# A change to a kernel

A Trainium2 kernel in Tile for eight cores. Each change is traced through the code before it is run; then its result is given, and at the end why.

## The inputs

From the reference program:

~~~python
kernel_name = 'mk_macaron_d1_jaxref_r8_f62fdc'
~~~

The reference program's inputs, by name, type and shape, before any split over the cores:

~~~text
L0_attn_hidden_states: bfloat16 [8, 512, 128]
L0_attn_W_in: bfloat16 [128, 256]
L0_attn_W_xproj: bfloat16 [128, 40]
L0_attn_W_dt: bfloat16 [8, 128]
L0_attn_b_dt: bfloat16 [128]
L0_attn_A_log: bfloat16 [128, 16]
L0_attn_D: bfloat16 [128]
L0_attn_W_out: bfloat16 [256, 128]
L0_attn_K_x: bfloat16 [128, 1, 4]
L0_attn_b_x: bfloat16 [128]
L0_attn_K_z: bfloat16 [128, 1, 4]
L0_attn_b_z: bfloat16 [128]
L0_ffn_router_w: bfloat16 [16, 128]
L0_ffn_bias: bfloat16 [16]
L0_ffn_gate_w: bfloat16 [16, 128, 128]
L0_ffn_up_w: bfloat16 [16, 128, 128]
L0_ffn_down_w: bfloat16 [16, 128, 128]
L0_ffn_sh_gate_w: bfloat16 [128, 256]
L0_ffn_sh_up_w: bfloat16 [128, 256]
L0_ffn_sh_down_w: bfloat16 [256, 128]
~~~

## The kernel

This version passes the check below.

~~~python
import numpy as np
from concourse import mybir, bass
from concourse.kernels.custom_comms.mesh import tile_mesh_allgather_device
F32 = mybir.dt.float32
F16 = mybir.dt.float16
BF16 = mybir.dt.bfloat16
I32 = mybir.dt.int32
ACT = mybir.ActivationFunctionType
ALU = mybir.AluOpType
AX = mybir.AxisListType
G8 = [list(range(8))]
P, L, H, NE, GN, W = 128, 512, 256, 16, 4, 258
def input_shard_spec():
    return {"L0_attn_hidden_states": (("core_a", "core_b", "hbm"), None, None)}
def kernel(tc, ins, outs):
    nc = tc.nc
    A = lambda k: ins["L0_attn_" + k]
    Fi = lambda k: ins["L0_ffn_" + k]
    out = outs[0]
    load = nc.scalar.preload_act_table_set
    LNE = "natural_log_exp_and_others"
    act = nc.scalar.activation
    V, Q, E = nc.vector, nc.gpsimd, mybir.EngineType
    with tc.sbuf_pool(name="w", bufs=1) as wp, tc.sbuf_pool(name="s", bufs=1) as sp, tc.sbuf_pool(
        name="r", bufs=2
    ) as rp, tc.psum_pool(name="ps", bufs=1) as pp:
        xin = wp.tile([P, 2, 2, P], BF16, name="xin")
        xv = A("hidden_states")[0].rearrange("(h p j) d -> p h j d", h=2, p=P)
        nc.sync.dma_start(out=xin[:, 0], in_=xv[:, 0])
        nc.scalar.dma_start(out=xin[:, 1], in_=xv[:, 1])
        id32 = wp.tile([P, P], F32, name="id32")
        idd = nc.inline_tensor(np.eye(P, dtype=np.float32), name="idd")
        nc.sync.dma_start(out=id32[:], in_=idd[:, :])
        rw = wp.tile([NE, P], BF16, name="rw")
        nc.scalar.dma_start(out=rw[:], in_=Fi("router_w")[:, :])
        alog = wp.tile([P, 16], BF16, name="alog")
        nc.gpsimd.dma_start(out=alog[:], in_=A("A_log")[:, :])
        biasb = wp.tile([P, NE], BF16, name="biasb")
        nc.gpsimd.dma_start(out=biasb[:], in_=Fi("bias")[:].partition_broadcast(P))
        lt_ = np.zeros((P, 16), np.float32)
        for g_ in range(4):
            lt_[:, g_ * 4 : g_ * 4 + g_] = 1.0
        ltd = nc.inline_tensor(lt_, name="ltd")
        ltm = wp.tile([P, 4, 4], F32, name="ltm")
        nc.gpsimd.dma_start(out=ltm[:].rearrange("p a b -> p (a b)"), in_=ltd[:, :])
        gw = wp.tile([P, NE + 2, P], BF16, name="gw")
        uw = wp.tile([P, NE + 2, P], BF16, name="uw")
        dw = wp.tile([P, NE + 2, P], BF16, name="dw")
        nc.sync.dma_start(out=gw[:, 0:2], in_=Fi("sh_gate_w")[:, :].rearrange("d (s f) -> d s f", s=2))
        nc.sync.dma_start(out=uw[:, 0:2], in_=Fi("sh_up_w")[:, :].rearrange("d (s f) -> d s f", s=2))
        win = wp.tile([P, 256], BF16, name="win")
        for a in range(0, NE, 4):
            if a == 8:
                nc.sync.dma_start(out=win[:], in_=A("W_in")[:, :])
            nc.sync.dma_start(out=gw[:, a + 2 : a + 6], in_=Fi("gate_w")[a : a + 4].rearrange("e d f -> d e f"))
            nc.sync.dma_start(out=uw[:, a + 2 : a + 6], in_=Fi("up_w")[a : a + 4].rearrange("e d f -> d e f"))
        shd = wp.tile([P, 2, P], BF16, name="shd")
        nc.sync.dma_start(out=shd[:], in_=Fi("sh_down_w")[:, :].rearrange("(s f) d -> f s d", s=2))
        for a in range(0, NE, 8):
            nc.sync.dma_start(out=dw[:, a + 2 : a + 10], in_=Fi("down_w")[a : a + 8].rearrange("e d f -> d e f"))
        kb = wp.tile([P, 2, L], BF16, name="kb")
        nc.gpsimd.dma_start(out=kb[:, 0], in_=A("K_x")[:, :, :].rearrange("c o k -> (c o k)").partition_broadcast(P))
        nc.gpsimd.dma_start(out=kb[:, 1], in_=A("K_z")[:, :, :].rearrange("c o k -> (c o k)").partition_broadcast(P))
        wxp = wp.tile([P, 40], BF16, name="wxp")
        nc.sync.dma_start(out=wxp[:], in_=A("W_xproj")[:, :])
        wdt = wp.tile([8, P], BF16, name="wdt")
        nc.sync.dma_start(out=wdt[:], in_=A("W_dt")[:, :])
        wout = wp.tile([P, 2, P], BF16, name="wout")
        nc.sync.dma_start(out=wout[:], in_=A("W_out")[:, :].rearrange("(s c) d -> c s d", s=2))
        xex = wp.tile([2, P], BF16, name="xex")
        nc.sync.dma_start(out=xex[:], in_=A("hidden_states")[0, H : H + 2])
        vecs = wp.tile([P, 4], BF16, name="vecs")
        for i, k in enumerate(["b_x", "b_z", "b_dt", "D"]):
            nc.gpsimd.dma_start(out=vecs[:, i : i + 1], in_=A(k)[:].unsqueeze(1))
        with tc.manual_schedule(engines={E.PE, E.Activation, E.DVE, E.Pool}):
            load(LNE)
            wz = wp.tile([P, L], F16, name="wz")
            V.memset(wz[:], 1.0)
            for _ in range(8):
                jp = pp.tile([P, L], F32, tag="h", bufs=2, name="jp")
                nc.tensor.matmul(jp[:], lhsT=wz[:, 0:P], rhs=wz[:], start=True, stop=True)
            eps = wp.tile([P, 1], F32, name="eps")
            V.memset(eps[:], 1e-5)
            mv1 = wp.tile([P, 3, 2], F32, name="mv1")
            V.memset(mv1[:], 1.0)
            wts = [wp.tile([P, n, NE + 1], F32, name=f"wt{i}") for i, n in enumerate((4, 2, 2))]
            for w_ in wts:
                V.memset(w_[:, :, NE : NE + 1], 1e-20)
            idb = wp.tile([P, P], BF16, name="idb")
            rwT = wp.tile([P, NE], F32, name="rwT")
            biasp = wp.tile([P, NE], F32, name="biasp")
            id16 = wp.tile([P, P], F16, name="id16")
            aneg = wp.tile([P, 16], F32, name="aneg")
            pad = sp.tile([P, L + 4], F16, name="pad")
            Q.memset(pad[:], 0.0)
            db = [sp.tile([P, NE, W], F16, name=f"db{c}") for c in range(2)]
            dA = [sp.tile([P, NE, W], F16, name=f"dA{c}") for c in range(2)]
            for c in range(2):
                Q.memset(db[c][:, :, 0:2], 0.0)
                Q.memset(dA[c][:, :, 0:2], 0.0)
            def weave(gen, fillers, every=1):
                for i, _ in enumerate(gen):
                    if fillers and i % every == 0:
                        fillers.pop(0)()
            def flush(fillers):
                while fillers:
                    fillers.pop(0)()
            def newton(mv, n, rs):
                v = rp.tile([P, n], F32, tag="nv", name="nv")
                t = rp.tile([P, n], F32, tag="nt", name="nt")
                V.tensor_scalar(v[:], mv, 1e-5, None, op0=ALU.add)
                V.tensor_scalar(t[:].bitcast(I32), v[:].bitcast(I32), 1, None, op0=ALU.logical_shift_right)
                yield
                V.tensor_scalar(
                    rs[:].bitcast(I32), t[:].bitcast(I32), -1.0, float(0x5F1FFFF9), op0=ALU.mult, op1=ALU.add
                )
                yield
                for k, m in ((0.703952253, 0.703952253 * 2.38924456), (0.5, 1.5)):
                    V.tensor_mul(t[:], rs[:], rs[:])
                    yield
                    V.scalar_tensor_tensor(t[:], t[:], -k, v[:], op0=ALU.mult, op1=ALU.mult)
                    yield
                    V.scalar_tensor_tensor(rs[:], t[:], m, rs[:], op0=ALU.add, op1=ALU.mult)
                    yield
            def stats(x, st, mv):
                V.bn_stats(st, x)
                V.bn_aggr(mv, st)
            def norm(dst, x, mv, rs):
                V.tensor_scalar(dst, x, mv[:, 0:1], rs, op0=ALU.subtract, op1=ALU.mult)
            def xpose(xn):
                pt = pp.tile([P, H], F32, tag="u", bufs=2, name="pt")
                for j in range(2):
                    nc.tensor.transpose(pt[:, j * P : (j + 1) * P], xn[j], id32[:])
                return pt
            def logits(x32, nt):
                lg = pp.tile([P, nt, NE], F32, tag="misc", bufs=2, name="lg")
                for j in range(nt):
                    nc.tensor.matmul(
                        lg[:, j], lhsT=x32[:, j * P : (j + 1) * P], rhs=rwT[:], start=(j == 0), stop=True,
                        skip_group_check=True,
                    )
                th = sp.tile([P, nt, NE], F32, tag=f"th{nt}", bufs=2, name="th")
                act(th[:], lg[:], ACT.Tanh, scale=0.5)
                return th
            def router(th, nt, c, wi):
                T = lambda shape, nm, dt=F32: sp.tile(shape, dt, tag=f"{nm}{nt}", bufs=2, name=nm)
                s = T([P, nt, NE], "s")
                V.scalar_tensor_tensor(
                    s[:], th[:], 0.5, biasp[:].unsqueeze(1).to_broadcast([P, nt, NE]), op0=ALU.mult, op1=ALU.add
                )
                sc = T([P, nt, NE], "sc")
                V.tensor_scalar(sc[:], th[:], 0.5, 0.5, op0=ALU.mult, op1=ALU.add)
                yield
                s4 = s[:].rearrange("p j (g a b) -> p (j g) a b", a=2, b=2)
                sm = T([P, nt * 4, 2], "sm")
                mx = T([P, nt * 4, 2], "mx")
                V.tensor_tensor(mx[:], s4[:, :, :, 0], s4[:, :, :, 1], op=ALU.max)
                V.tensor_tensor(sm[:], s4[:, :, :, 0], s4[:, :, :, 1], op=ALU.add)
                t1 = T([P, nt * 4], "t1")
                t2 = T([P, nt * 4], "t2")
                V.tensor_tensor(t1[:], mx[:, :, 0], mx[:, :, 1], op=ALU.add)
                V.tensor_tensor(t2[:], sm[:, :, 0], sm[:, :, 1], op=ALU.max)
                yield
                gs = T([P, nt, 4], "gs")
                V.tensor_tensor(gs[:].rearrange("p j g -> p (j g)"), t1[:], t2[:], op=ALU.max)
                yield
                cc = T([P, nt, 4, 2, 4], "cc")
                gj = gs[:].unsqueeze(2).to_broadcast([P, nt, 4, 4])
                gi = gs[:].unsqueeze(3).to_broadcast([P, nt, 4, 4])
                V.tensor_tensor(cc[:, :, :, 1], gj, gi, op=ALU.is_equal)
                V.tensor_tensor(cc[:, :, :, 0], gj, gi, op=ALU.is_gt)
                V.tensor_mul(cc[:, :, :, 1], cc[:, :, :, 1], ltm[:].unsqueeze(1).to_broadcast([P, nt, 4, 4]))
                yield
                rank = T([P, nt * 4], "rank")
                V.tensor_reduce(rank[:], cc[:].rearrange("p j g a h -> p (j g) (a h)"), axis=AX.X, op=ALU.add)
                yield
                ms = T([P, nt, NE], "ms")
                m4 = ms[:].rearrange("p j (g e) -> p (j g) e", e=4)
                V.scalar_tensor_tensor(
                    m4, rank[:].unsqueeze(2).to_broadcast([P, nt * 4, 4]), 1.5,
                    s[:].rearrange("p j (g e) -> p (j g) e", e=4), op0=ALU.is_lt, op1=ALU.mult,
                )
                em1 = T([P, nt * 4], "em1")
                V.tensor_scalar(em1[:], rank[:], 1.5, -1.0, op0=ALU.is_ge, op1=ALU.mult)
                yield
                V.tensor_add(m4, m4, em1[:].unsqueeze(2).to_broadcast([P, nt * 4, 4]))
                yield
                t8 = T([P, nt, 8], "t8")
                for j in range(nt):
                    V.max(t8[:, j], ms[:, j])
                V.memset(t8[:, :, 4:8], -3.0e38)
                yield
                mr = T([P, nt, NE], "mr")
                for j in range(nt):
                    V.match_replace(out=mr[:, j], in_to_replace=t8[:, j], in_values=ms[:, j], imm_value=-1.0e38)
                yield
                wt = wts[wi]
                V.scalar_tensor_tensor(wt[:, 0:nt, 0:NE], mr[:], -1.0e38, sc[:], op0=ALU.is_equal, op1=ALU.mult)
                yield
                den = T([P, nt], "den")
                V.tensor_reduce(den[:], wt[:, 0:nt], axis=AX.X, op=ALU.add)
                yield
                V.reciprocal(den[:], den[:])
                yield
                V.scalar_tensor_tensor(
                    c[:], wt[:, 0:nt, 0:NE], 1.25, den[:].unsqueeze(2).to_broadcast([P, nt, NE]), op0=ALU.mult, op1=ALU.mult
                )
            def c_rows(c, nt):
                ctp = pp.tile([NE, nt * P], F16, tag="misc", bufs=2, name="ctp")
                for j in range(nt):
                    nc.tensor.transpose(ctp[:, j * P : (j + 1) * P], c[:, j], id16[:])
                return ctp
            class Half:
                def __init__(self, xT, off, cb, c=None, j0=0, acc=None):
                    self.xT, self.off, self.cb, self.c, self.j0 = xT, off, cb, c, j0
                    self.h, self.u, self.g, self.a, self.p, self.acc = {}, {}, {}, {}, {}, acc
                def hu(self, q, part=3):
                    if part & 1:
                        self.h[q] = pp.tile([P, 2, H], F32, tag="h", bufs=2, name="hp")
                    if part & 2:
                        self.u[q] = pp.tile([P, 2, H], F32, tag="u", bufs=2, name="up")
                    for t, w in [(self.h[q], gw)] * (part & 1) + ([(self.u[q], uw)] if part & 2 else []):
                        for i in range(2):
                            nc.tensor.matmul(
                                t[:, i], lhsT=w[:, 2 * q + i], rhs=self.xT[:, self.off : self.off + H],
                                start=(i == 0), stop=True, skip_group_check=True,
                            )
                def sil(self, q):
                    self.g[q] = rp.tile([P, 2, H], F16, tag="g", bufs=10, name="g")
                    act(self.g[q][:], self.h[q][:], ACT.Silu)
                def ev(self, q):
                    t = rp.tile([P, 2, H], F16, tag="u16", bufs=9, name="u16")
                    nc.scalar.copy(t[:], self.u[q][:])
                    self.u[q] = t
                def pr(self, q, eng=None):
                    self.a[q] = rp.tile([P, 2, H], F16, tag="a", bufs=16, name="a")
                    (eng or V).tensor_mul(self.a[q][:], self.g[q][:], self.u[q][:])
                def cpe(self, q):
                    self.p[q] = pp.tile([P, 2, H], F32, tag="misc", bufs=2, name="cpe")
                    for i in range(2):
                        for j in range(2):
                            e = 2 * q - 2 + i
                            nc.tensor.matmul(
                                self.p[q][:, i, j * P : (j + 1) * P],
                                lhsT=self.c[:, self.j0 + j, e : e + 1].to_broadcast([P, P]), rhs=id16[:],
                                start=(i + j == 0), stop=True, skip_group_check=True,
                            )
                def cm(self, q, eng=None):
                    a2 = rp.tile([P, 2, H], F16, tag="a2", bufs=8, name="a2")
                    cv = self.p[q][:] if q in self.p else self.cb[:, 2 * q - 2 : 2 * q]
                    (eng or V).tensor_mul(a2[:], self.a[q][:], cv)
                    self.a[q] = a2
                def base(self, ident, res):
                    for j in range(2):
                        nc.tensor.matmul(
                            self.acc[:, j], lhsT=ident, rhs=res[:, j], start=(j == 0), stop=False,
                            skip_group_check=True,
                        )
                def dn(self, q):
                    for i in range(2):
                        for j in range(2):
                            nc.tensor.matmul(
                                self.acc[:, j], lhsT=self.a[q][:, i, j * P : (j + 1) * P], rhs=dw[:, 2 * q + i],
                                start=False, stop=(q == 8 and i == 1), skip_group_check=True,
                            )
            xs = [xin[:, h, j] for h in range(2) for j in range(2)]
            st0 = sp.tile([P, 4, 6], F32, name="st0")
            mv0 = sp.tile([P, 4, 2], F32, name="mv0")
            rs0 = sp.tile([P, 4], F32, name="rs0")
            xn0 = sp.tile([P, 4, P], F32, name="xn0")
            for j in range(4):
                V.bn_stats(st0[:, j], xs[j])
            for j in range(4):
                V.bn_aggr(mv0[:, j], st0[:, j])
            V.tensor_copy(idb[:], id32[:])
            act(rs0[:], mv0[:, :, 1], ACT.Ln, bias=eps[:])
            act(rs0[:], rs0[:], ACT.Exp, scale=-0.5)
            act(aneg[:], alog[:], ACT.Exp)
            load("silu_and_others")
            ps0 = pp.tile([P, NE], BF16, tag="misc", bufs=2, name="ps0")
            nc.tensor.transpose(ps0[:], rw[:], idb[:NE, :NE])
            V.tensor_copy(id16[:], id32[:])
            for j in range(4):
                norm(xn0[:, j], xs[j], mv0[:, j], rs0[:, j : j + 1])
            xT = sp.tile([P, L], F16, tag="xT", bufs=2, name="xT")
            x32 = sp.tile([P, L], F32, name="x32")
            V.tensor_copy(rwT[:], ps0[:])
            for h in range(2):
                pt = xpose([xn0[:, 2 * h], xn0[:, 2 * h + 1]])
                V.tensor_copy(x32[:, h * H : (h + 1) * H], pt[:])
                nc.scalar.copy(xT[:, h * H : (h + 1) * H], pt[:])
            V.tensor_scalar(biasp[:], biasb[:], 0.5, None, op0=ALU.add)
            cb = sp.tile([P, 2, NE, H], F16, tag="cb", name="cb")
            c1 = sp.tile([P, 4, NE], F16, name="c1")
            accA = pp.tile([P, 3, P], F32, tag="acc0", name="accA")
            accB = pp.tile([P, 2, P], F32, tag="acc1", name="accB")
            FA = Half(xT, 0, cb[:, 0], c1, 0, accA)
            FB = Half(xT, H, cb[:, 1], c1, 2, accB)
            FA.hu(0, 1)
            FA.sil(0)
            th = logits(x32, 4)
            FA.hu(0, 2)
            FA.ev(0)
            for q in range(1, 6):
                FA.hu(q)
                FA.sil(q)
                FA.ev(q)
            for _ in router(th, 4, c1, 0):
                pass
            Q.tensor_scalar_mul(aneg[:], aneg[:], -1.0)
            wk = wp.tile([P, 2, 4, P], F16, name="wk")
            for h in range(2):
                for k in range(4):
                    Q.tensor_mul(
                        wk[:, h, k, :], win[:, h * P : (h + 1) * P],
                        kb[:, h].rearrange("p (c k) -> p k c", k=4)[:, k, :],
                    )
            Q.tensor_scalar_mul(dw[:, 0:2], shd[:], 0.5)
            vec = wp.tile([P, 4], F32, name="vec")
            dwo = wp.tile([P, P], F16, name="dwo")
            wxT = wp.tile([8, P], BF16, name="wxT")
            mdt = wp.tile([P, P], F16, name="mdt")
            def fb(q):
                FB.hu(q)
                FB.sil(q)
                if q < 7:
                    FB.ev(q)
            cT = sp.tile([NE, L], F16, name="cT")
            ctp = c_rows(c1, 4)
            FA.cpe(1)
            FA.pr(0)
            V.tensor_copy(cT[:], ctp[:])
            for e in range(6, NE):
                (nc.sync, nc.gpsimd)[e % 2].dma_start(
                    out=cb[:, 0, e], in_=cT[e : e + 1, 0:H].unsqueeze(1).to_broadcast([1, P, H])
                )
            cd = tc.dram_tile([NE, H], F16, name="cd1")
            nc.sync.dma_start(out=cd[:, :], in_=cT[:, H:])
            for e in range(0, NE, 4):
                nc.sync.dma_start(out=cb[:, 1, e : e + 4], in_=cd[e : e + 4, :].partition_broadcast(P))
            FA.hu(6)
            FA.sil(6)
            FA.ev(6)
            FA.pr(1)
            FA.cm(1)
            FA.cpe(2)
            FA.hu(7)
            FA.sil(7)
            FA.pr(2)
            FA.cm(2)
            hx = pp.tile([P, 2, NE + 2, 2], F32, tag="misc", bufs=2, name="hx")
            for i, w in enumerate((gw, uw)):
                for q in range(NE + 2):
                    nc.tensor.matmul(
                        hx[:, i, q], lhsT=w[:, q], rhs=xT[:, H:L:P], start=(i + q == 0), stop=True,
                        skip_group_check=True,
                    )
            FA.pr(7)
            FA.hu(8)
            FA.sil(8)
            gx = sp.tile([P, NE + 2, 2], F16, name="gx")
            ux = sp.tile([P, NE + 2, 2], F16, name="ux")
            ax = sp.tile([P, NE + 2, 2], F16, name="ax")
            act(gx[:], hx[:, 0], ACT.Silu)
            nc.scalar.copy(ux[:], hx[:, 1])
            FA.cpe(3)
            FA.base(idb[:], xin[:, 0])
            nc.tensor.matmul(
                accA[0:2, 2], lhsT=idb[0:2, 0:2], rhs=xex[:], start=False, stop=False, skip_group_check=True
            )
            FA.dn(0)
            FA.dn(1)
            FA.pr(3)
            FA.pr(8)
            fb(0)
            FA.cm(3)
            cxb = pp.tile([P, 2, NE], F32, tag="misc", bufs=2, name="cxb")
            for j in range(2):
                nc.tensor.matmul(
                    cxb[:, j], lhsT=id16[:, 0:1].to_broadcast([P, P]), rhs=c1[:, 2 + j], start=(j == 0), stop=True,
                    skip_group_check=True,
                )
            V.tensor_mul(ax[:], gx[:], ux[:])
            V.tensor_mul(ax[:, 2:], ax[:, 2:], cxb[:].rearrange("p j e -> p e j"))
            FA.dn(2)
            fb(1)
            FA.dn(3)
            for e in range(NE + 2):
                nc.tensor.matmul(
                    accA[0:2, 2], lhsT=ax[:, e], rhs=dw[:, e], start=False, stop=(e == NE + 1),
                    skip_group_check=True,
                )
            FA.pr(4)
            FA.cm(4)
            FA.pr(5)
            FA.cm(5)
            FA.pr(6)
            fb(2)
            FA.dn(4)
            FA.dn(5)
            FA.cm(6)
            FA.cm(7)
            FA.cm(8)
            fb(3)
            FA.dn(6)
            FA.dn(7)
            FA.dn(8)
            fb(4)
            for q in range(2):
                FB.pr(q, Q)
            Q.tensor_copy(vec[:], vecs[:])
            Q.tensor_scalar_mul(dwo[:], wout[:, 0, :], vec[:, 3:4])
            for q in range(2, 5):
                FB.pr(q, Q)
            ps1 = pp.tile([8, P], BF16, tag="misc", bufs=2, name="ps1")
            nc.tensor.transpose(ps1[:], wxp[:, 0:8], idb[:])
            ps2 = pp.tile([P, P], F32, tag="misc", bufs=2, name="ps2")
            fb(5)
            x1 = sp.tile([P, 2, 2, P], F32, name="x1")
            u = sp.tile([P, L], F16, name="u")
            z = sp.tile([P, L], F16, name="z")
            dl = sp.tile([P, L], F32, name="dl")
            du = sp.tile([P, L], F16, name="du")
            st1 = sp.tile([P, 3, 6], F32, name="st1")
            for j in range(2):
                V.bn_stats(st1[:, j], accA[:, j])
            V.bn_stats(st1[0:2, 2], accA[0:2, 2])
            for j in range(2):
                V.bn_aggr(mv1[:, j], st1[:, j])
            V.bn_aggr(mv1[0:2, 2], st1[0:2, 2])
            rs1 = sp.tile([P, 3], F32, name="rs1")
            def w1():
                V.tensor_copy(wxT[:], ps1[:])
                nc.tensor.matmul(ps2[:], lhsT=wxT[:], rhs=wdt[:], start=True, stop=True)
            fl = [w1, lambda: None, lambda: None, lambda: None, lambda: V.tensor_copy(mdt[:], ps2[:])]
            weave(newton(mv1[:, :, 1], 3, rs1), fl)
            fb(6)
            FB.pr(5, Q)
            FB.pr(6, Q)
            FB.base(idb[:], xin[:, 1])
            FB.dn(0)
            fb(7)
            xn1 = sp.tile([P, 3, P], F16, tag="xn1", bufs=2, name="xn1")
            for j in range(2):
                norm(xn1[:, j], accA[:, j], mv1[:, j], rs1[:, j : j + 1])
            norm(xn1[0:2, 2], accA[0:2, 2], mv1[0:2, 2], rs1[0:2, 2:3])
            ptm = pp.tile([P, 3, P], F16, tag="misc", bufs=2, name="ptm")
            for j in range(2):
                nc.tensor.transpose(ptm[:, j], xn1[:, j], id16[:])
            nc.tensor.transpose(ptm[:, 2, 0:2], xn1[0:2, 2], id16[0:2, 0:2])
            V.tensor_copy(pad[:, 1 : 1 + H].rearrange("p (t j) -> p j t", j=2), ptm[:, 0:2])
            V.tensor_copy(pad[:, 1 + H : 3 + H], ptm[:, 2, 0:2])
            FB.pr(7)
            fb(8)
            def conv(h, t0, n):
                cp = pp.tile([P, n], F32, tag="h", bufs=2, name="cp")
                for k in range(4):
                    nc.tensor.matmul(
                        cp[:], lhsT=wk[:, h, k], rhs=pad[:, t0 + k : t0 + k + n], start=(k == 0), stop=(k == 3)
                    )
                return cp
            cu0 = conv(0, 0, H)
            load("gelu_and_others")
            act(u[:, 0:H], cu0[:], ACT.Gelu, bias=vec[:, 0:1])
            load("softplus")
            for q in range(1, 4):
                FB.cm(q)
            FB.pr(8)
            for q in range(4, 6):
                FB.cm(q)
            bcb = [sp.tile([P, 32, H], F16, name=f"bcb{c}") for c in range(2)]
            opsA = pp.tile([P, 2, P], F32, tag="acc0", name="opsA")
            ops = [opsA, None]
            def bc_out(c, bcp):
                bc = rp.tile([32, H], F16, tag="bc", name="bc")
                if c == 0:
                    V.tensor_copy(bc[:], bcp[:])
                else:
                    nc.scalar.copy(bc[:], bcp[:])
                bd = tc.dram_tile([32, H], F16, name=f"bd{c}")
                nc.sync.dma_start(out=bd[:, :], in_=bc[:])
                for n in range((16, 0)[c], (20, 4)[c]):
                    nc.sync.dma_start(out=bcb[c][:, n], in_=bc[n : n + 1, :].unsqueeze(1).to_broadcast([1, P, H]))
                for o in ((16,) if c else ()) + (4, 20, 8, 24, 12, 28):
                    nc.sync.dma_start(out=bcb[c][:, o : o + 4], in_=bd[o : o + 4, :].partition_broadcast(P))
            def proj(c):
                cs = slice(c * H, (c + 1) * H)
                vp = pp.tile([P, H], F32, tag="h", bufs=2, name="vp")
                nc.tensor.matmul(vp[:], lhsT=mdt[:], rhs=u[:, cs], start=True, stop=True)
                if c == 0:
                    bcp = pp.tile([32, H], F32, tag="u", bufs=2, name="bcp")
                    nc.tensor.matmul(bcp[:], lhsT=wxp[:, 8:40], rhs=u[:, cs], start=True, stop=True)
                    bc_out(0, bcp)
                act(dl[:, cs], vp[:], ACT.Softplus, bias=vec[:, 2:3])
                load(LNE)
            def oterm(c, src, w):
                for j in range(2):
                    nc.tensor.matmul(
                        ops[c][:, j], lhsT=src[:, c * H + j : (c + 1) * H : 2], rhs=w, start=False,
                        stop=False, skip_group_check=True,
                    )
            def obase(c):
                for j in range(2):
                    nc.tensor.matmul(
                        ops[c][:, j], lhsT=id32[:], rhs=x1[:, c, j], start=(j == 0), stop=False,
                        skip_group_check=True,
                    )
            def exps(c, lo, hi):
                for n in range(lo, hi):
                    act(dA[c][:, n, 2:], dl[:, c * H : (c + 1) * H], ACT.Exp, scale=aneg[:, n : n + 1])
            V.tensor_copy(x1[:, 0], accA[:, 0:2])
            proj(0)
            bb0 = []
            for n in range(0, 4, 2):
                bp = pp.tile([P, 2, H], F32, tag="misc", bufs=2, name="bp")
                for i in range(2):
                    nc.tensor.matmul(
                        bp[:, i], lhsT=wxp[:, 8 + n + i : 9 + n + i].to_broadcast([P, P]), rhs=u[:, 0:H],
                        start=(i == 0), stop=True, skip_group_check=True,
                    )
                bb0.append(bp)
            obase(0)
            oterm(0, u, dwo[:])
            for q in range(1, 6):
                FB.dn(q)
            for q in range(6, 9):
                FB.cm(q)
                FB.dn(q)
            st2 = sp.tile([P, 2, 6], F32, name="st2")
            mv2 = sp.tile([P, 2, 2], F32, name="mv2")
            rs2 = sp.tile([P, 2], F32, name="rs2")
            def bs(c):
                return slice(c * H, (c + 1) * H)
            def mkdu(c):
                V.tensor_mul(du[:, bs(c)], dl[:, bs(c)], u[:, bs(c)])
            def dbu(c, g):
                n0 = g * GN
                if c == 0 and g == 0:
                    for n in range(0, 4, 2):
                        V.tensor_mul(
                            db[c][:, n : n + 2, 2:], bb0[n // 2][:], du[:, bs(c)].unsqueeze(1).to_broadcast([P, 2, H])
                        )
                    return
                k = 4 if g == 0 else 2
                V.tensor_mul(
                    db[c][:, n0 : n0 + k, 2:], bcb[c][:, n0 : n0 + k],
                    du[:, bs(c)].unsqueeze(1).to_broadcast([P, k, H]),
                )
            def dbq(c, g):
                n0 = g * GN + 2
                Q.tensor_mul(
                    db[c][:, n0 : n0 + 2, 2:], bcb[c][:, n0 : n0 + 2],
                    du[:, bs(c)].unsqueeze(1).to_broadcast([P, 2, H]),
                )
            hh, hc = {}, {}
            fl_ = lambda t: t.rearrange("p n l -> p (n l)")
            def scan(c, g):
                n0 = g * GN
                hh[c, g] = rp.tile([P, GN, W], F16, tag="hh", name="hh")
                V.tensor_tensor_scan(
                    fl_(hh[c, g][:]), fl_(dA[c][:, n0 : n0 + GN]), fl_(db[c][:, n0 : n0 + GN]), 0.0,
                    op0=ALU.mult, op1=ALU.add,
                )
                if c == 0:
                    Q.tensor_copy(db[1][:, n0 : n0 + GN, 1:2], hh[c, g][:, :, W - 1 : W])
            def hcm(c, g):
                n0 = g * GN
                hc[c, g] = rp.tile([P, GN, H], F16, tag="hc", name="hc")
                k = 4 if g == 3 else 2
                V.tensor_mul(hc[c, g][:, 0:k], hh[c, g][:, 0:k, 2:], bcb[c][:, 16 + n0 : 16 + n0 + k])
                if k < 4:
                    Q.tensor_mul(hc[c, g][:, k:4], hh[c, g][:, k:4, 2:], bcb[c][:, 16 + n0 + k : 20 + n0])
            def op(c, g):
                for n in range(GN):
                    for j in range(2):
                        nc.tensor.matmul(
                            ops[c][:, j], lhsT=hc[c, g][:, n, j::2], rhs=wout[:, 0], start=False,
                            stop=(g == 3 and n == 3), skip_group_check=True,
                        )
            mkdu(0)
            dbu(0, 0)
            dbq(0, 1)
            for j in range(2):
                V.bn_stats(st2[:, j], accB[:, j])
            for j in range(2):
                V.bn_aggr(mv2[:, j], st2[:, j])
            exps(0, 0, 6)
            act(rs2[:], mv2[:, :, 1], ACT.Ln, bias=eps[:])
            act(rs2[:], rs2[:], ACT.Exp, scale=-0.5)
            exps(0, 6, 12)
            scan(0, 0)
            xn2 = sp.tile([P, 3, P], F16, tag="xn1", bufs=2, name="xn2")
            for j in range(2):
                norm(xn2[:, j], accB[:, j], mv2[:, j], rs2[:, j : j + 1])
            nc.scalar.copy(x1[:, 1], accB[:])
            exps(0, 12, NE)
            ptm2 = pp.tile([P, 2, P], F16, tag="misc", bufs=2, name="ptm2")
            for j in range(2):
                nc.tensor.transpose(ptm2[:, j], xn2[:, j], id16[:])
            dbu(0, 1)
            hcm(0, 0)
            V.tensor_copy(pad[:, 3 + H : 1 + L].rearrange("p (t j) -> p j t", j=2), ptm2[:, 0:2, 1:P])
            dbq(0, 2)
            cu1 = conv(0, H, H)
            load("gelu_and_others")
            act(u[:, H:L], cu1[:], ACT.Gelu, bias=vec[:, 0:1])
            cz = conv(1, 0, L)
            act(z[:], cz[:], ACT.Gelu, bias=vec[:, 1:2])
            bcp = pp.tile([32, H], F32, tag="u", bufs=2, name="bcp")
            nc.tensor.matmul(bcp[:], lhsT=wxp[:, 8:40], rhs=u[:, H:L], start=True, stop=True)
            bc_out(1, bcp)
            load("softplus")
            scan(0, 1)
            dbu(0, 2)
            hcm(0, 1)
            dbq(0, 3)
            proj(1)
            op(0, 0)
            opsB = pp.tile([P, 2, P], F32, tag="acc1", name="opsB")
            ops[1] = opsB
            obase(1)
            op(0, 1)
            scan(0, 2)
            dbu(0, 3)
            hcm(0, 2)
            op(0, 2)
            oterm(0, z, wout[:, 1])
            oterm(1, u, dwo[:])
            oterm(1, z, wout[:, 1])
            mkdu(1)
            scan(0, 3)
            exps(1, 0, 10)
            dbq(1, 1)
            hcm(0, 3)
            op(0, 3)
            dbu(1, 0)
            x2 = sp.tile([P, 2, 2, P], F32, name="x2")
            xT2 = sp.tile([P, L], F16, tag="xT", bufs=2, name="xT2")
            x322 = sp.tile([P, L], F32, tag="x322", name="x322")
            cb2 = sp.tile([P, NE, H], F16, tag="cb", name="cb2")
            c2 = [sp.tile([P, 2, NE], F16, name=f"c2{c}") for c in range(2)]
            st3 = sp.tile([P, 2, 2, 6], F32, name="st3")
            mv3 = sp.tile([P, 2, 2, 2], F32, name="mv3")
            rs3 = [sp.tile([P, 2], F32, name=f"rs3{c}") for c in range(2)]
            xn3 = sp.tile([P, 2, 2, P], F32, name="xn3")
            GA = Half(xT2, 0, cb2, c2[0], 0)
            GB = Half(xT2, H, None, c2[1], 0)
            def stats3(c):
                for j in range(2):
                    V.bn_stats(st3[:, c, j], ops[c][:, j])
                for j in range(2):
                    V.bn_aggr(mv3[:, c, j], st3[:, c, j])
            def norm3(c):
                for j in range(2):
                    norm(xn3[:, c, j], ops[c][:, j], mv3[:, c, j], rs3[c][:, j : j + 1])
            nop = lambda: None
            def steps(gen, n):
                for _ in range(n):
                    next(gen, None)
            def ga(q, ev=True):
                GA.hu(q)
                GA.sil(q)
                if ev:
                    GA.ev(q)
            def gb(q, ev=True):
                GB.hu(q)
                GB.sil(q)
                if ev:
                    GB.ev(q)
            dbu(1, 1)
            stats3(0)
            scan(1, 0)
            act(rs3[0][:], mv3[:, 0, :, 1], ACT.Ln, bias=eps[:])
            act(rs3[0][:], rs3[0][:], ACT.Exp, scale=-0.5)
            exps(1, 10, NE)
            load("silu_and_others")
            norm3(0)
            ptA = xpose([xn3[:, 0, 0], xn3[:, 0, 1]])
            nc.scalar.copy(xT2[:, 0:H], ptA[:])
            nc.scalar.copy(x322[:, 0:H], ptA[:])
            GA.hu(0, 1)
            GA.sil(0)
            thA = logits(x322[:, 0:H], 2)
            GA.hu(0, 2)
            GA.ev(0)
            hcm(1, 0)
            dbq(1, 2)
            nc.scalar.copy(x2[:, 0], ops[0][:])
            ga(1)
            op(1, 0)
            scan(1, 1)
            dbu(1, 2)
            hcm(1, 1)
            dbq(1, 3)
            ga(2)
            op(1, 1)
            ga(3)
            scan(1, 2)
            ra = router(thA, 2, c2[0], 1)
            steps(ra, 2)
            dbu(1, 3)
            steps(ra, 1)
            hcm(1, 2)
            steps(ra, 2)
            GA.pr(0, Q)
            ga(4)
            op(1, 2)
            ga(5)
            GA.pr(2, Q)
            ga(6)
            scan(1, 3)
            steps(ra, 1)
            hcm(1, 3)
            ga(7)
            op(1, 3)
            ga(8)
            steps(ra, 3)
            GA.pr(1)
            stats3(1)
            nb = newton(mv3[:, 1, :, 1], 2, rs3[1])
            for i in range(9):
                steps(nb, 1)
                steps(ra, 1)
                if i in (5, 7):
                    GA.pr(i - 2)
            steps(ra, 20)
            ctpA = c_rows(c2[0], 2)
            cTA = sp.tile([NE, H], F16, tag="cT2", name="cTA")
            norm3(1)
            GA.pr(4, Q)
            ptB = xpose([xn3[:, 1, 0], xn3[:, 1, 1]])
            V.tensor_copy(cTA[:], ctpA[:])
            V.tensor_copy(x322[:, H:L], ptB[:])
            nc.scalar.copy(xT2[:, H:L], ptB[:])
            cdA = tc.dram_tile([NE, H], F16, name="cd2")
            nc.sync.dma_start(out=cdA[:, :], in_=cTA[:])
            for e in range(4):
                nc.sync.dma_start(out=cb2[:, e], in_=cTA[e : e + 1, :].unsqueeze(1).to_broadcast([1, P, H]))
            for e in range(4, NE, 4):
                nc.sync.dma_start(out=cb2[:, e : e + 4], in_=cdA[e : e + 4, :].partition_broadcast(P))
            GB.hu(0, 1)
            GB.sil(0)
            thB = logits(x322[:, H:L], 2)
            GB.hu(0, 2)
            GB.ev(0)
            gb(1)
            accA2 = pp.tile([P, 2, P], F32, tag="acc0", name="accA2")
            GA.acc = accA2
            gb(2)
            nc.scalar.copy(x2[:, 1], ops[1][:])
            gb(3)
            gb(4)
            GA.pr(6)
            GA.pr(7)
            GA.pr(8)
            for q in range(1, 6):
                GA.cm(q, Q)
            fl = [nop, nop, lambda: GB.pr(0), nop, nop, lambda: GB.pr(1), nop, nop, lambda: GB.pr(2),
                  nop, nop, nop]
            weave(router(thB, 2, c2[1], 2), fl)
            GB.cpe(1)
            GB.cpe(2)
            gb(5)
            accB2 = pp.tile([P, 2, P], F32, tag="acc1", name="accB2")
            GB.acc = accB2
            GB.base(id32[:], x2[:, 1])
            GB.dn(0)
            GA.base(id32[:], x2[:, 0])
            GA.dn(0)
            GA.dn(1)
            GB.pr(3)
            GB.cm(1)
            GA.cm(6)
            gb(6)
            GB.cpe(3)
            GB.cm(2)
            GB.dn(1)
            GB.cpe(4)
            gb(7, False)
            GA.dn(2)
            GA.cm(7)
            GB.pr(4)
            GB.cm(3)
            GB.cpe(5)
            GB.dn(2)
            gb(8, False)
            GA.dn(3)
            GA.cm(8)
            GB.pr(5)
            GB.cm(4)
            GB.cpe(6)
            GB.dn(3)
            GA.dn(4)
            GA.dn(6)
            GA.dn(7)
            GA.dn(8)
            GA.dn(5)
            mine = [sp.tile([P, 2, P], BF16, name=f"mine{c}") for c in range(2)]
            every = [sp.tile([P, 8, 2 * P], BF16, name=f"every{c}") for c in range(2)]
            GB.pr(6)
            GB.cm(5)
            GB.cpe(7)
            GB.dn(4)
            nc.scalar.copy(mine[0][:], accA2[:])
            GB.pr(7)
            GB.cm(6)
            GB.cpe(8)
            GB.dn(5)
            GB.pr(8)
            GB.cm(7)
            GB.dn(6)
            GB.cm(8)
            GB.dn(7)
            GB.dn(8)
            nc.scalar.copy(mine[1][:], accB2[:])
        for c in range(2):
            tile_mesh_allgather_device(
                tc, every[c][:], mine[c][:].rearrange("p j d -> p (j d)"), "R p f -> S p R f", replica_groups=G8,
                stream=c,
            )
            nc.sync.dma_start(
                out=out[:, c * H : (c + 1) * H, :].rearrange("r (p j) d -> p r (j d)", p=P), in_=every[c][:]
            )
~~~

## The check

Each version is built for the chip and then run in the instruction-level simulator with its race detector on. The run must end, and the outputs must be finite and agree with the reference within bounds. A version can fail by a data race, a semaphore race, a deadlock, NaN or inf, wrong values, a read of memory that it has not written, or a refusal by the build. The simulator fills memory that was never written with NaN and refuses most reads of bytes that still belong to an earlier tile. Tile gives a tile its slot at its first write; tiles of one tag take their slots in the order in which the code first writes them, while other ready work may be reordered; a deadlock over slots is found when the kernel is built. The race detector takes semaphore waits and drains, with what follows from them, as order. Queue order serves between TensorE's matmuls and transposes, except in the row-tile case below; on another engine it does not order a compute instruction's write after an earlier compute instruction's read, whatever the distance. It also counts as data races, when nothing orders them, two engines on one PSUM bank and 32-partition quadrant, reads included; two matmuls from different row tiles of one tiling mode into one bank and quadrant; and two Pool instructions in which different Q7 cores both read or both write the same 16 partitions, the cores being counted from each operand's start partition. A wait on an engine's compute instruction covers its earlier compute instructions. Most reads of SBUF or PSUM bytes last written under another tensor's name are refused, padding included.

## Change 1, to the kernel above

~~~diff
--- before.py
+++ after.py
@@ -76,7 +76,7 @@
             load(LNE)
             wz = wp.tile([P, L], F16, name="wz")
             V.memset(wz[:], 1.0)
-            for _ in range(8):
+            for _ in range(6):
                 jp = pp.tile([P, L], F32, tag="h", bufs=2, name="jp")
                 nc.tensor.matmul(jp[:], lhsT=wz[:, 0:P], rhs=wz[:], start=True, stop=True)
             eps = wp.tile([P, 1], F32, name="eps")
@@ -246,7 +246,7 @@
                                 start=(i + j == 0), stop=True, skip_group_check=True,
                             )
                 def cm(self, q, eng=None):
-                    a2 = rp.tile([P, 2, H], F16, tag="a2", bufs=8, name="a2")
+                    a2 = rp.tile([P, 2, H], F16, tag="a2", bufs=16, name="a2")
                     cv = self.p[q][:] if q in self.p else self.cb[:, 2 * q - 2 : 2 * q]
                     (eng or V).tensor_mul(a2[:], self.a[q][:], cv)
                     self.a[q] = a2
@@ -280,11 +280,11 @@
             ps0 = pp.tile([P, NE], BF16, tag="misc", bufs=2, name="ps0")
             nc.tensor.transpose(ps0[:], rw[:], idb[:NE, :NE])
             V.tensor_copy(id16[:], id32[:])
+            V.tensor_copy(rwT[:], ps0[:])
             for j in range(4):
                 norm(xn0[:, j], xs[j], mv0[:, j], rs0[:, j : j + 1])
             xT = sp.tile([P, L], F16, tag="xT", bufs=2, name="xT")
             x32 = sp.tile([P, L], F32, name="x32")
-            V.tensor_copy(rwT[:], ps0[:])
             for h in range(2):
                 pt = xpose([xn0[:, 2 * h], xn0[:, 2 * h + 1]])
                 V.tensor_copy(x32[:, h * H : (h + 1) * H], pt[:])
@@ -296,10 +296,9 @@
             accB = pp.tile([P, 2, P], F32, tag="acc1", name="accB")
             FA = Half(xT, 0, cb[:, 0], c1, 0, accA)
             FB = Half(xT, H, cb[:, 1], c1, 2, accB)
-            FA.hu(0, 1)
+            th = logits(x32, 4)
+            FA.hu(0)
             FA.sil(0)
-            th = logits(x32, 4)
-            FA.hu(0, 2)
             FA.ev(0)
             for q in range(1, 6):
                 FA.hu(q)
@@ -329,6 +328,7 @@
             ctp = c_rows(c1, 4)
             FA.cpe(1)
             FA.pr(0)
+            FA.pr(1)
             V.tensor_copy(cT[:], ctp[:])
             for e in range(6, NE):
                 (nc.sync, nc.gpsimd)[e % 2].dma_start(
@@ -341,12 +341,12 @@
             FA.hu(6)
             FA.sil(6)
             FA.ev(6)
-            FA.pr(1)
+            FA.pr(2)
             FA.cm(1)
             FA.cpe(2)
             FA.hu(7)
             FA.sil(7)
-            FA.pr(2)
+            FA.pr(3)
             FA.cm(2)
             hx = pp.tile([P, 2, NE + 2, 2], F32, tag="misc", bufs=2, name="hx")
             for i, w in enumerate((gw, uw)):
@@ -364,15 +364,14 @@
             act(gx[:], hx[:, 0], ACT.Silu)
             nc.scalar.copy(ux[:], hx[:, 1])
             FA.cpe(3)
+            fb(0)
             FA.base(idb[:], xin[:, 0])
             nc.tensor.matmul(
                 accA[0:2, 2], lhsT=idb[0:2, 0:2], rhs=xex[:], start=False, stop=False, skip_group_check=True
             )
             FA.dn(0)
             FA.dn(1)
-            FA.pr(3)
             FA.pr(8)
-            fb(0)
             FA.cm(3)
             cxb = pp.tile([P, 2, NE], F32, tag="misc", bufs=2, name="cxb")
             for j in range(2):
@@ -380,27 +379,27 @@
                     cxb[:, j], lhsT=id16[:, 0:1].to_broadcast([P, P]), rhs=c1[:, 2 + j], start=(j == 0), stop=True,
                     skip_group_check=True,
                 )
+            FA.pr(4)
             V.tensor_mul(ax[:], gx[:], ux[:])
-            V.tensor_mul(ax[:, 2:], ax[:, 2:], cxb[:].rearrange("p j e -> p e j"))
             FA.dn(2)
             fb(1)
             FA.dn(3)
+            FA.pr(5)
+            V.tensor_mul(ax[:, 2:], ax[:, 2:], cxb[:].rearrange("p j e -> p e j"))
+            FA.cm(4)
+            FA.pr(6)
+            FA.cm(5)
+            fb(2)
+            FA.dn(4)
             for e in range(NE + 2):
                 nc.tensor.matmul(
                     accA[0:2, 2], lhsT=ax[:, e], rhs=dw[:, e], start=False, stop=(e == NE + 1),
                     skip_group_check=True,
                 )
-            FA.pr(4)
-            FA.cm(4)
-            FA.pr(5)
-            FA.cm(5)
-            FA.pr(6)
-            fb(2)
-            FA.dn(4)
+            FA.cm(7)
+            FA.cm(6)
+            FA.cm(8)
             FA.dn(5)
-            FA.cm(6)
-            FA.cm(7)
-            FA.cm(8)
             fb(3)
             FA.dn(6)
             FA.dn(7)
@@ -440,6 +439,7 @@
             FB.base(idb[:], xin[:, 1])
             FB.dn(0)
             fb(7)
+            fb(8)
             xn1 = sp.tile([P, 3, P], F16, tag="xn1", bufs=2, name="xn1")
             for j in range(2):
                 norm(xn1[:, j], accA[:, j], mv1[:, j], rs1[:, j : j + 1])
@@ -451,7 +451,6 @@
             V.tensor_copy(pad[:, 1 : 1 + H].rearrange("p (t j) -> p j t", j=2), ptm[:, 0:2])
             V.tensor_copy(pad[:, 1 + H : 3 + H], ptm[:, 2, 0:2])
             FB.pr(7)
-            fb(8)
             def conv(h, t0, n):
                 cp = pp.tile([P, n], F32, tag="h", bufs=2, name="cp")
                 for k in range(4):
@@ -465,6 +464,8 @@
             load("softplus")
             for q in range(1, 4):
                 FB.cm(q)
+                if q < 3:
+                    FB.dn(q)
             FB.pr(8)
             for q in range(4, 6):
                 FB.cm(q)
@@ -519,13 +520,13 @@
                         start=(i == 0), stop=True, skip_group_check=True,
                     )
                 bb0.append(bp)
-            obase(0)
-            oterm(0, u, dwo[:])
-            for q in range(1, 6):
+            for q in range(3, 6):
                 FB.dn(q)
             for q in range(6, 9):
                 FB.cm(q)
                 FB.dn(q)
+            obase(0)
+            oterm(0, u, dwo[:])
             st2 = sp.tile([P, 2, 6], F32, name="st2")
             mv2 = sp.tile([P, 2, 2], F32, name="mv2")
             rs2 = sp.tile([P, 2], F32, name="rs2")
@@ -715,21 +716,22 @@
             op(1, 3)
             ga(8)
             steps(ra, 3)
-            GA.pr(1)
             stats3(1)
             nb = newton(mv3[:, 1, :, 1], 2, rs3[1])
             for i in range(9):
                 steps(nb, 1)
                 steps(ra, 1)
                 if i in (5, 7):
-                    GA.pr(i - 2)
+                    GA.pr(i - 4)
             steps(ra, 20)
             ctpA = c_rows(c2[0], 2)
             cTA = sp.tile([NE, H], F16, tag="cT2", name="cTA")
+            nc.scalar.copy(cTA[:], ctpA[:])
             norm3(1)
             GA.pr(4, Q)
+            GA.pr(5, Q)
+            GA.pr(6, Q)
             ptB = xpose([xn3[:, 1, 0], xn3[:, 1, 1]])
-            V.tensor_copy(cTA[:], ctpA[:])
             V.tensor_copy(x322[:, H:L], ptB[:])
             nc.scalar.copy(xT2[:, H:L], ptB[:])
             cdA = tc.dram_tile([NE, H], F16, name="cd2")
@@ -738,11 +740,8 @@
                 nc.sync.dma_start(out=cb2[:, e], in_=cTA[e : e + 1, :].unsqueeze(1).to_broadcast([1, P, H]))
             for e in range(4, NE, 4):
                 nc.sync.dma_start(out=cb2[:, e : e + 4], in_=cdA[e : e + 4, :].partition_broadcast(P))
-            GB.hu(0, 1)
-            GB.sil(0)
             thB = logits(x322[:, H:L], 2)
-            GB.hu(0, 2)
-            GB.ev(0)
+            gb(0)
             gb(1)
             accA2 = pp.tile([P, 2, P], F32, tag="acc0", name="accA2")
             GA.acc = accA2
@@ -750,10 +749,9 @@
             nc.scalar.copy(x2[:, 1], ops[1][:])
             gb(3)
             gb(4)
-            GA.pr(6)
             GA.pr(7)
             GA.pr(8)
-            for q in range(1, 6):
+            for q in range(1, 9):
                 GA.cm(q, Q)
             fl = [nop, nop, lambda: GB.pr(0), nop, nop, lambda: GB.pr(1), nop, nop, lambda: GB.pr(2),
                   nop, nop, nop]
@@ -765,50 +763,47 @@
             GB.acc = accB2
             GB.base(id32[:], x2[:, 1])
             GB.dn(0)
+            GB.pr(3)
+            GB.cm(1)
+            GB.cpe(3)
+            gb(6)
+            GB.pr(4)
+            GB.cm(2)
+            GB.cpe(4)
+            GB.dn(1)
             GA.base(id32[:], x2[:, 0])
             GA.dn(0)
             GA.dn(1)
-            GB.pr(3)
-            GB.cm(1)
-            GA.cm(6)
-            gb(6)
-            GB.cpe(3)
-            GB.cm(2)
-            GB.dn(1)
-            GB.cpe(4)
             gb(7, False)
-            GA.dn(2)
-            GA.cm(7)
-            GB.pr(4)
             GB.cm(3)
             GB.cpe(5)
             GB.dn(2)
-            gb(8, False)
-            GA.dn(3)
-            GA.cm(8)
+            GA.dn(2)
             GB.pr(5)
             GB.cm(4)
+            gb(8, False)
+            GB.dn(3)
             GB.cpe(6)
-            GB.dn(3)
+            GA.dn(3)
+            GB.pr(6)
+            GB.cm(5)
+            GB.dn(4)
             GA.dn(4)
+            GB.cpe(7)
+            GB.pr(7)
+            GB.cm(6)
+            GB.dn(5)
+            GB.cpe(8)
+            GA.dn(5)
             GA.dn(6)
             GA.dn(7)
             GA.dn(8)
-            GA.dn(5)
-            mine = [sp.tile([P, 2, P], BF16, name=f"mine{c}") for c in range(2)]
-            every = [sp.tile([P, 8, 2 * P], BF16, name=f"every{c}") for c in range(2)]
-            GB.pr(6)
-            GB.cm(5)
-            GB.cpe(7)
-            GB.dn(4)
-            nc.scalar.copy(mine[0][:], accA2[:])
-            GB.pr(7)
-            GB.cm(6)
-            GB.cpe(8)
-            GB.dn(5)
             GB.pr(8)
             GB.cm(7)
             GB.dn(6)
+            mine = [sp.tile([P, 2, P], BF16, name=f"mine{c}") for c in range(2)]
+            every = [sp.tile([P, 8, 2 * P], BF16, name=f"every{c}") for c in range(2)]
+            nc.scalar.copy(mine[0][:], accA2[:])
             GB.cm(8)
             GB.dn(7)
             GB.dn(8)
~~~

### Trace

1. The diff, in order.
   - Warm-up loop 8 to 6 (tag `h`).
   - `a2` bufs 8 to 16.
   - `rwT` copy ahead of the first norms (`ps0`, `misc`).
   - `logits` ahead of a whole `FA.hu(0)`.
   - FA: `pr(1..6)`, `fb(0)`, the `ax` product and its 18 matmuls, `cm(6..8)` and `dn(5)` move.
   - `fb(8)` ahead of the `xn1` norms.
   - `FB.dn(1)`, `FB.dn(2)` into the `cm` loop; `obase(0)`, `oterm(0, u, ...)` after `FB.dn(8)`.
   - GA: `pr` redistributed, `cTA` copy to ScalarE, all eight `cm` on Pool.
   - `logits` B ahead of `gb(0)`.
   - Tail: GA and GB calls interleaved anew, `mine` later.

2. Space first, since `a2` grows by 8 × 1024 = 8192 bytes per partition. Adding with each tile rounded up to 32 bytes:
   - `w`: `gw`/`uw`/`dw` 13824, `kb` 2048, `wk` 2048, `xin` 1024, `wz` 1024, `wts` 608, the rest 4640: 25216.
   - `s`: `db`+`dA` 33024, `bcb` 32768, `cb` 16384, `every` 8192, router tags 6880, `th` 768, `xn0`/`xT`/`x32` 6144, `x1`/`u`/`z`/`dl`/`du` 7168, `xn1` 1536, `x2`/`x322`/`xn3` 6144, `pad` 1056, `cT` 1024, `cTA` 512, `mine` 1024, small tiles 1152: 123776.
   - `r`: `g` 10240, `u16` 9216, `a` 16384, `a2` 16384, `hh` 4160, `hc` 4096, `bc` 1024, `nv`/`nt` 128: 61632.
   
   Together 210624. The Trainium skill's SBUF page gives about 208 KiB usable, so about 2368 remain. It fits on these numbers, narrowly; the collective's body is not printed, so any space it takes is not counted.

3. PSUM: `h` 2, `u` 2, `misc` 2, `acc0`, `acc1` make eight banks, unchanged. Six `jp` tiles are unread; the pair of slots then serves `hp` as before.

4. Start. Does `rwT` have its source? `ps0` is transposed just above on TensorE, needing `rw` and `idb`, both earlier. The norms wait only for ScalarE's `rs0`. `logits(x32, 4)` reads `x32` and `rwT`, both earlier on VectorE; `FA.hu(0)` follows on TensorE with `h` and `u` slots free or drained by the `pt` copies. Nothing waits forward.

5. FA products, each once: 0, 1, 2, 3, 7, 8, 4, 5, 6. `pr(1)`..`pr(3)` read `g` and `u16` from `sil`/`ev` issued before `c_rows`. `cm`: 1, 2, 3, 4, 5, 7, 6, 8; q = 1..3 read `cpe`, q = 4..8 read `cb[:, 0, 6:16]`, exactly the rows the e = 6..15 DMAs fill. `misc` runs ctp, cpe1, cpe2, hx, cpe3, cxb: cpe2 needs the `cT` copy, hx needs `cm(1)`, cpe3 needs `cm(2)`, cxb needs the `gx`/`ux` reads. Every such reader precedes in its own queue.

6. Can `fb(0)` ahead of `FA.base` stall? Its `u` tile takes u7's slot, freed by `FA.pr(7)`, which VectorE reaches after `cm(2)`; `cm(2)` needs cpe2, already issued. `fb(1)` takes u8's slot, freed by `FA.pr(8)`, which needs only u8 and g8. Between them TensorE runs `dn(0)`, `dn(1)`, cxb, `dn(2)`, each fed by earlier products. `g` has 10 slots: nine FA tiles, then `FB.sil(0)`; `FB.sil(1)` needs one release, and `pr(0)` gave it. `u16` has 9: FA 0..6, `FB.ev(0)`, `FB.ev(1)`; `FB.ev(2)` also uses a release. No cycle.

7. accA bank. `base` with `start=(j == 0)` clears the bits once, then columns 128..255 and `accA[0:2, 2]` overwrite; all later matmuls add. Moving the `ax` group behind `dn(4)` leaves that first clear ahead of it. Both halves of `ax` are written before: `V.tensor_mul(ax[:], gx[:], ux[:])`, then the `cxb` product. The sum is the same.

8. `fb(8)` earlier: `u` for q = 7 and 8 both stay in PSUM. u8 takes u6's slot after `FB.ev(6)`; the next `u` tile, `bcp`, comes after `FB.pr(7)` and `FB.pr(8)`. `sil(8)` still precedes `load("gelu_and_others")`, so the table set is right.

9. FB sums. `dn(1)` and `dn(2)` follow their `cm` calls and `FB.base`. Then 3, 4, 5 and 6..8 follow: each q once. VectorE's `cm(6)` sits behind `V.tensor_copy(bc[:], bcp[:])`, whose matmul precedes those `dn` calls on TensorE. Delayed `obase(0)` writes opsA in `acc0` with its own clear; accA's last readers, the norms and `V.tensor_copy(x1[:, 0], accA[:, 0:2])`, come before. `op(0, 0)` is later, so no addend precedes the clear.

10. GA products: `i - 4` at i = 5, 7 gives 1 and 3; with 0 and 2 earlier, 4, 5, 6 on Pool and 7, 8 on VectorE, all nine occur. Are Pool's operands legal? For 4..6 `ev` made SBUF copies, and `ga(8)` also evacuated; `GA.cm` on Pool reads `cb2` because `GA.p` is empty. No PSUM operand. The `cTA` copy on ScalarE reads fp16 PSUM and writes SBUF; it waits for the router, which waits for no later ScalarE work.

11. Slots in the tail. `u16`: nine GA, then `GB.ev(0..4)` need five releases: 0, 2, 1, 3, 4 are issued before `gb(0)`, with 5 and 6 too. `a`: GA nine plus GB nine is 18 over 16; the last two use releases from Pool's `cm` or `GA.dn(0)`. Pool waits only for the `cb2` DMAs and earlier products. `a2`: eight GA and eight GB fit 16, with all FA and FB tiles consumed earlier, so Pool finishing eight `cm` before `GA.dn(1)` needs no TensorE progress beyond that.

12. GB pairs in `misc`: cpe1, cpe2; `cm(1)` then cpe3; `cm(2)` then cpe4; `cm(3)` then cpe5; `cm(4)`, cpe6; `cm(5)`, cpe7; `cm(6)`, cpe8. Each release precedes, and each `cm(q)` follows `pr(q)` and `cpe(q)`: `pr(3)` before `cm(3)`, `pr(4)`, up to `pr(8)` before `cm(8)`. `gb(7)` and `gb(8)` take u5's and u6's slots after their `ev`.

13. Sums in the tail: GB dn 0..8 each once after `GB.base`, GA dn 0..8 each once after `GA.base`. `accA2` needs opsA's readers, `stats3(0)`, `norm3(0)` and the `x2[:, 0]` copy, all earlier. `mine[0]` follows `GA.dn(8)`, and `mine[1]` follows `GB.dn(8)`.

14. Weighed: every moved reader keeps its writer before it, and slot waits point backward. The riskiest new access is Pool writing eight GA `a2` tiles before their `dn` calls, closed by `bufs=16`. The remaining doubt is the roughly 2368-byte margin. A pass is the forecast.

Verdict before the run: it passes the check (chance of passing: 86 in 100).

### Result

The version passed the check.

## Why change 1 passed

A near version deadlocked:

~~~text
concourse.bass_interp.DeadlockException: Deadlock detected!
Tile a2_1380 (needed by I-1381, InstTensorTensor from kernel.py::251) is waiting for a slot of tag 'a2' (without tag= or offset=, a tile's tag is its name) of pool 'r' (bufs=8); all of that tag's slots are held by a2_1292, a2_1294, a2_1296, a2_1298, a2_1300, a2_1302, a2_1304, a2_1306.
Tile cpe_1382 (needed by I-1383, InstMatmult from kernel.py::243) is waiting for a slot of tag 'misc' of pool 'ps' (bufs=2); all of that tag's slots are held by cpe_1351, cpe_1356.
If the tiles on a line above must be live at the same time, raise bufs= for their tag or give some of them another tag.
[cut]
~~~

From that version to this one:

~~~diff
--- before.py
+++ after.py
@@ -247,5 +247,5 @@
                             )
                 def cm(self, q, eng=None):
-                    a2 = rp.tile([P, 2, H], F16, tag="a2", bufs=8, name="a2")
+                    a2 = rp.tile([P, 2, H], F16, tag="a2", bufs=16, name="a2")
                     cv = self.p[q][:] if q in self.p else self.cb[:, 2 * q - 2 : 2 * q]
                     (eng or V).tensor_mul(a2[:], self.a[q][:], cv)
~~~

The place where this could most easily have broken is the GA down-projection queue. `for q in range(1, 9): GA.cm(q, Q)` now writes eight `a2` tiles before any `GA.dn(1)` can free one. `GB.cm(1)` therefore writes the ninth, and in TensorE's written order `GA.dn(1)` comes after `GB.cpe(3)`, `GB.cpe(4)` and `GB.dn(1)`.

With `bufs=8` this closes a cycle, and the message shows two of its links. `a2_1380` is the tile of `GB.cm(1)`: its eight holders are numbered two apart, as the loop of `GA.cm(q, Q)` makes them, and it is the next `a2` tile written. `cpe_1382` is that of `GB.cpe(3)`, and it waits on two `misc` slots held by `cpe_1351` and `cpe_1356`, those of `GB.cpe(1)` and `GB.cpe(2)`: with one number for each tile and each instruction, counting on from `GB.cpe(1)` at 1351 gives 1380 for `GB.cm(1)` and 1382 for `GB.cpe(3)`. The first is released only by `GB.cm(1)`. So `GB.cm(1)` needs `GA.dn(1)`, and TensorE cannot reach that past `GB.cpe(3)`.

`bufs=16` removes the first wait: eight GA plus eight GB tiles need no release in the tail, and the FA and FB tiles were consumed earlier. `GB.cm(1)` then runs, frees a `misc` slot, and TensorE goes on to `GA.dn(1)`.

The rule is the settled one: one tag's tiles take slots in code order, and a slot cycle is found at build. The near version never became a program, so nothing reaches a chip; the pass settles nothing about the chip.

The trace in hindsight. The forecast was right. Step 11 decided it: "eight GA and eight GB fit 16"; step 12's `misc` chain completes it.

Step 2 is false in one term: "router tags 6880". The nt=4 tags sum to 2272 bytes and the nt=2 tags to 1152; with two buffers each that is 6848. The `s` sum is then 123744, not "123776"; the total 210592, not "210624"; the margin about 2,200, not "2368 remain". Step 14 repeats "2368-byte margin".

The pass settles the space doubt, including the collective's body, which step 2 left uncounted because it is not printed. It settles the slot orders of steps 6, 11 and 12 too, since a slot cycle would have been found at build.

To carry over. When a reorder puts more writes of a tag ahead of the matmuls that free them, count the tag's live tiles up to the first release in that engine's written order and compare with `bufs`; here eight tiles before `GA.dn(1)` made the ninth write close a cycle.
